# A change to a kernel

A Trainium2 kernel in raw Bass. Each change is traced through the code before it is run; then its result is given, and at the end why.

## The inputs

From the reference program:

~~~python
kernel_name = 'mk_decoder_preln_d1_seqx_r4_e86fe8'
~~~

The reference program's inputs, by name, type and shape:

~~~text
x: float32 [16, 256, 512]
fside_S2_0: float32 [256]
ctx_2048: float32 [16, 256, 512]
L0_attn_w_qkv: float32 [1536, 512]
L0_attn_w_proj: float32 [512, 512]
L0_xattn_k: float32 [32, 512]
L0_ffn_gate_w: float32 [512, 1536]
L0_ffn_up_w: float32 [512, 1536]
L0_ffn_down_w: float32 [1536, 512]
L0_ffn_gate_scale: float32 [1536]
L0_ffn_up_scale: float32 [1536]
L0_ffn_down_scale: float32 [512]
~~~

## The kernel

This version passes the check below. Parts that the changes do not touch are left out, as marked.

~~~python
from contextlib import ExitStack
import concourse.bass as bass
from concourse import mybir
F32 = mybir.dt.float32
F16 = mybir.dt.float16
BF16 = mybir.dt.bfloat16
I16 = mybir.dt.int16
I32 = mybir.dt.int32
ALU = mybir.AluOpType
ACT = mybir.ActivationFunctionType
AXIS = mybir.AxisListType
P = 128
# ... lines 13 to 22 left out
    def wait_ge(self, sem, value):
        if value > self.seen.get(sem, 0):
            self.eng.wait_ge(sem, value)
            self.seen[sem] = value
# ... lines 27 to 45 left out
def decoder_kernel(nc, x, skip, ctx_in, w_qkv, w_proj, k_turned, w_gate, w_up, w_down,
                   gate_scale, up_scale, down_scale, x1_dram, wq8_dram, out):
    V, S, G, T, Y = nc.vector, nc.scalar, nc.gpsimd, nc.tensor, nc.sync
    B, N, C = x.shape
    HEADS, D = 16, C // 16
    CB = C // P
    NT = N // P
    M_HEADS, M_POS = k_turned.shape[0], N // k_turned.shape[0]
    INNER = w_gate.shape[1]
    IB = INNER // P
    SCORE_SCALE = float(D) ** -0.5
    PAIRS = HEADS // 2
    HALVES = 2
    H_HEADS = HEADS // HALVES
    HP = PAIRS // HALVES
# ... lines 61 to 64 left out
    PIECE = 768
    PIECES = 2 * CB * INNER // PIECE
    NX, NPACK, NP = 8, 3, 3
    HIGH_ON_ACT = (1, 2, 3, 4, 5, 6, 7)
    with ExitStack() as ctx:
# ... lines 70 to 83 left out
        wmax = sb(ctx, "wmax", [P, 2, PIECES // 2], F32)
# ... lines 85 to 122 left out
        fw_pow = [q(f"fw_pow{i}", [P, PIECE], F32) for i in range(2)]
# ... lines 124 to 126 left out
        blockmax = [q(f"blockmax{i}", [P, PAIRS, 6], F32) for i in range(2)]
# ... lines 128 to 160 left out
        planes = q("planes", [P, 2, L], I16)
        vT = q("vT", [P, LB, MT], F32)
        kv_skip = q("kv_skip", [P, LB * B, M_POS], F32)
        g_skip = q("g_skip", [P, LB * B], F32)
        c_skip = q("c_skip", [P, LB, MT], F32)
        kv_all = [q(f"kv{i}", [P, LB, B, M_POS, M_POS], F32) for i in range(2)]
        kv = [kv_all[i // LB][:, i % LB] for i in range(2 * LB)]
        kv_sum = q("kv_sum", [P, B, M_POS, M_POS], F32)
        kv12 = q("kv12", [P, B, M_POS, M_POS], F32)
        shared = [q(f"shared{i}", [P, HALF], F32) for i in range(6)]
        toep_own = q("toep_own", [P, 3, P], F32)
        z = q("z", [P, HB, M_POS, M_POS], F32)
        oT = [q(f"oT{i}", [P, LB, MT], F32) for i in range(2)]
        fn = [q(f"fn{i}", [P, C], F32) for i in range(2)]
        fnh = q("fnh", [P, GROUP, C], F16)
        fnl = q("fnl", [P, GROUP, C], F16)
        fT = q("fT", [P, CB, 2, GN], F16)
        sil = [q(f"sil{i}", [P, GN], F32) for i in range(2)]
        fu = [q(f"fu{i}", [P, GN], F32) for i in range(2)]
        fuH = q("fuH", [P, IB, GN], F16)
        fuL = [q(f"fuL{i}", [P, GN], F16) for i in range(IB - 4)]
        with ExitStack() as down_prep:
            d_raw = [sb(down_prep, f"d_raw{i}", [P, C], F32) for i in range(2)]
            d_pow = [sb(down_prep, f"d_pow{i}", [P, C], F32) for i in range(2)]
        fuL += [q(f"fuL{i}", [P, GN], F16) for i in range(IB - 4, IB)]
        yo = [q(f"yo{i}", [P, C], F32) for i in range(2)]
        x1_head = x1_dram.rearrange("(b h i) c -> h b i c", h=M_HEADS, i=M_POS)
        out_head = out.rearrange("b (h i) c -> h b i c", h=M_HEADS)
        ctx_head = ctx_in.rearrange("b (h i) c -> h b i c", h=M_HEADS)
        const_done = signal("const_done")
        C_IDENT, C_BASE, C_MASKS, C_PART1, C_ONCE = 2, 8, 13, 17, 22
        tables_in = signal("tables_in")
        x_in, x1_out, x1_last = signals("x_in", 4), signals("x1_out", NX), signals("x1_last", NT)
        wraw_in = signals("wraw_in", 4)
        vec_step, act_step, pool_step = signal("vec_step"), signal("act_step"), signal("pool_step")
        stats_done, var_done, shift_done, xn_done = signal("stats"), signal("var"), signal("shift"), signal("xn")
        xmax_done, c_done, inv_done = signal("xmax"), signal("c"), signal("inv")
        xround_done, diag_done = signal("xround"), signal("diag")
        cbc_pe, cbc_done, xqT_pe, xqT_done = signal("cbc_pe"), signal("cbc"), signal("xqT_pe"), signal("xqT")
        wsum_dve, wsum_act, wtot_pe, wscale_done = signal("wsum_dve"), signal("wsum_act"), signal("wtot_pe"), signal("wscale")
        tern_dve, tern_act, wtr_pe = signal("tern_dve"), signal("tern_act"), signal("wtr_pe")
        wT_act, wT_dve = signal("wT_act"), signal("wT_dve")
        tab_pe, tab_done = signal("tab_pe"), signal("tab")
        qk_pe, qk_scaled, qk_high, qk_low = signal("qk_pe"), signal("qk_scaled"), signal("qk_high"), signal("qk_low")
        first_low = signal("first_low")
        packed = signals("packed", NPACK)
        v_pe, v_high, v_low = signal("v_pe"), signal("v_high"), signal("v_low")
        s_pe, max_done = signal("s_pe"), signal("max")
        negmax_done, mT_pe, mT_high, mT_low = signal("negmax"), signal("mT_pe"), signal("mT_high"), signal("mT_low")
        st_pe, exp_done = signal("st_pe"), signal("exp")
        high_act, high_dve, low_done = signal("p_high_act"), signal("p_high_dve"), signal("p_low")
        pv_pe, pv_out = signal("pv_pe"), signal("pv_out")
        o_mult, omax_done, ostep_done, oscale_done = signal("o_mult"), signal("omax"), signal("ostep"), signal("oscale")
        o_sum, o_round, c2_done = signal("o_sum"), signal("o_round"), signal("c2")
        oqT_pe, oqT_done = signal("oqT_pe"), signal("oqT")
        proj_pe, x1_done = signal("proj_pe"), signal("x1")
        fw_in, fw_stored = signals("fw_in", 2), signal("fw_stored")
        fw_mask, fw_pow_done, fw_scaled, fw_added, fw_taken = (signal("fw_mask"), signal("fw_pow"), signal("fw_scaled"),
                                                               signal("fw_added"), signal("fw_taken"))
        m_xin, m_cin, m_tin = signals("m_xin", GROUP), signal("m_cin"), signal("m_tin")
        m_xrows = signals("m_xrows", 2)
        m_toep, m_var, m_rstd, m_shift, m_v = (signal("m_toep"), signal("m_var"), signal("m_rstd"),
                                               signal("m_shift"), signal("m_v"))
        m_split, m_turned, m_ojoin, m_xsum = signal("m_split"), signal("m_turned"), signal("m_ojoin"), signal("m_xsum")
        m_ctr, m_cT, m_vtr, m_vT = signal("m_ctr"), signal("m_cT"), signal("m_vtr"), signal("m_vT")
        m_kvk, m_g, m_ck, m_oc = signal("m_kvk"), signal("m_g"), signal("m_ck"), signal("m_oc")
        m_kv, m_kvp, m_kvs = signal("m_kv"), signal("m_kvp"), signal("m_kvs")
        m_own, m_sh, m_shc = signal("m_own"), signal("m_sh"), signal("m_shc")
        m_y, m_zm, m_z, m_o, m_x2 = signal("m_y"), signal("m_zm"), signal("m_z"), signal("m_o"), signal("m_x2")
        gate_up_in = signal("gate_up_in")
        d_in = signals("d_in", 2)
        d_pow_done, d_added, d_taken = signal("d_pow"), signal("d_added"), signal("d_taken")
        mx_done, mall_done, bound_done = signal("mx"), signal("mall"), signal("bound")
        f_var, f_rstd, f_shift, f_n, f_nh, f_nl = (signal("f_var"), signal("f_rstd"), signal("f_shift"),
                                                   signal("f_n"), signal("f_nh"), signal("f_nl"))
        f_turned = signal("f_turned")
        f_tr, f_T, f_gu, f_silu, f_fuse = signal("f_tr"), signal("f_T"), signal("f_gu"), signal("f_silu"), signal("f_fuse")
        f_fh, f_fl, f_down, f_y, f_out = signal("f_fh"), signal("f_fl"), signal("f_down"), signal("f_y"), signal("f_out")
        f_stored = signals("f_stored", 2)
        PROB = HP + 2
# ... lines 241 to 247 stand in the diff
        NEXT_TURN_AT, NEXT_COPY_AT, NEXT_OUT_AT = (5, 6), (6, 7), 7
        def out_count(b, t):
# ... lines 250 to 256 stand in the diff
        def pair(t, lag):
            n = t - lag
            return n if 0 <= n < B * PAIRS else None
        def batches(t, begin, steps, first=0):
            for b in range(first, B):
                k = t - begin - b * PAIRS
# ... lines 263 to 269 stand in the diff
            at = (FIRST_V_SPLIT_AT if split else FIRST_V_AT) if b == 0 else (V_SPLIT_AT if split else V_AT)
            return at.index(k) if k in at else None
        def halves(t):
            for use in range(max(0, t // HP - 2), t // HP + 1):
# ... lines 274 to 284 stand in the diff
            if p in HIGH_ON_ACT:
                return high_act, b * len(HIGH_ON_ACT) + HIGH_ON_ACT.index(p) + 1
            other = [i for i in range(PAIRS) if i not in HIGH_ON_ACT]
            return high_dve, b * len(other) + other.index(p) + 1
        W_ORDER = (1, 0, 2, 3)
        def wT_by_act(i, ob):
            return i == 0 or (i >= 2 and ob % 2 == 0)
        def wT_copies(i, ob, by_act):
            done = W_ORDER[:W_ORDER.index(i)]
            return (sum(wT_by_act(j, o) == by_act for j in done for o in range(WB))
                    + sum(wT_by_act(i, o) == by_act for o in range(ob + 1)))
        def w_turned(i, ob):
            return WB * W_ORDER.index(i) + ob + 1
        def low_made(n):
            on_dve = len(FIRST_LOW_ON_DVE)
            if n in FIRST_LOW_ON_DVE:
                return first_low, FIRST_LOW_ON_DVE.index(n) + 1
            return qk_low, n + 1 - (on_dve if n >= 4 else 0)
        def turning(t):
            for i, at in ((2, V_WEIGHTS_AT), (3, PROJ_WEIGHTS_AT)):
                if t in at:
                    yield i, range(2 * at.index(t), 2 * at.index(t) + 2)
        def wT_ready(w, i):
            w.wait_ge(wT_act, wT_copies(i, WB - 1, True))
            w.wait_ge(wT_dve, wT_copies(i, WB - 1, False))
        def qk_groups(s):
            return s % 2, 2 * (s // 2)
        def wait_packed(w, b):
            w.wait_ge(packed[b % NPACK], 16 * 4 * R * (b // NPACK + 1))
        def projected(w):
            w.wait_ge(xqT_pe, 2 * B)
            w.wait_ge(cbc_pe, B)
            w.wait_ge(qk_scaled, 4 * B)
            w.wait_ge(qk_high, 4 * B)
            w.wait_ge(*low_made(4 * B - 1))
            w.wait_ge(v_pe, 2 * B)
            for b in range(B - NPACK, B):
                wait_packed(w, b)
        def scored(w):
            projected(w)
            w.wait_ge(s_pe, B * PAIRS)
            w.wait_ge(st_pe, B * PAIRS)
        def x1_stored_but_two(w):
            for b in range(B - NX, B - 2):
                w.wait_ge(x1_out[b % NX], 16 * (b // NX + 1))
        def x1_stored(w, t):
            x1_stored_but_two(w)
            w.wait_ge(x1_last[t], 32)
        def part1_done(w):
            for t in range(NT):
                x1_stored(w, t)
            for h in range(2):
                w.wait_ge(m_xrows[h], 32)
            w.wait_ge(fw_stored, 16 * PIECES)
            w.wait_ge(fw_pow_done, PIECES)
            w.wait_ge(fw_taken, PIECES)
        HEAD_STEPS = 2 * LB
        GROUP_STEPS = GROUP * HEAD_STEPS
        NORM_STEPS, UNITS, UNIT_STEPS = 7, 2 * IB + 2 * GROUP, 2 * IB + 2 * GROUP + 3
        GROUP_NORM_AT = GROUP_STEPS + 2
        UNIT_AT = GROUP_NORM_AT + NORM_STEPS
        MIX_STEPS = M_HEADS * HEAD_STEPS
        ALL_STEPS = UNIT_AT + (GROUPS - 1) * GROUP_STEPS + UNIT_STEPS
        DOWN_ORDER = [(t, half) for j in range(0, GROUP, 2) for half in range(2) for t in (j, j + 1)]
        DOWN_END = [2 * IB + DOWN_ORDER.index((t, 1)) for t in range(GROUP)]
        PREPARE_STEPS = 9
        SHARED_FROM, SHARED_STEPS, SHARED_ROWS = GROUP + 1, 6, (0, 2, 1, 3)
        def row_bank(n):
            if n < 2 * LB * GROUP:
                return (y_bank + gu_tiles + [shared_bank])[n % 6]
            return y_bank[n % 2]
        def n_shared(h, s):
            return SHARED_STEPS * (h - SHARED_FROM) + s + 1
        def row_of(h, s):
            return SHARED_ROWS[s // 2]
        SCALE_DOWN_AT = 20
        def groups(g, begin, steps):
            for gi in range(GROUPS):
                k = g - begin - gi * GROUP_STEPS
                if 0 <= k < steps:
# ... lines 365 to 400 left out
        def tensor_program(tensor):
# ... lines 402 to 454 left out
            def row_max(n):
                b, p = divmod(n, PAIRS)
# ... lines 457 to 474 left out
            def probabilities(n):
                b, p = divmod(n, PAIRS)
# ... lines 477 to 495 left out
            def weigh(n):
                b, p = divmod(n, PAIRS)
# ... lines 498 to 547 left out
            for t in STEPS:
# ... lines 549 to 557 left out
                for b, k in batches(t, FINISH, 14):
# ... lines 559 to 583 left out
                for b, k in batches(t, NORM_AT, LOAD_AHEAD + 11, 2):
                    for j in range(2):
                        if k == LOAD_AHEAD + X_TURN_AT[j]:
                            turn_xq(b, j)
                    if k == LOAD_AHEAD + 9:
# ... lines 589 to 593 left out
            w.wait_ge(max_done, B * PAIRS)
# ... lines 595 to 707 left out
        def vector_program(vector):
# ... lines 709 to 776 left out
            def split_v(b, t):
# ... lines 778 to 781 left out
                if b >= 3:
                    w.wait_ge(pv_pe, PAIRS * (b - 2))
# ... lines 784 to 789 left out
            def take_max(n):
                b, p = divmod(n, PAIRS)
# ... lines 792 to 806 left out
                nt, bank = nmT[use % 2], misc1.of["mT", use]
                w.wait_ge(mT_high, use + 1)
                V.tensor_tensor(nt[32:64, :], bank[0:32, 0:N], nt[0:32, :], ALU.subtract).then_inc(mT_low, 1)
            def high_part(n):
                w.wait_ge(exp_done, n + 1)
                if n >= NP:
                    w.wait_ge(pv_pe, n - NP + 1)
                V.tensor_copy(pH[n % NP][:], pT[n % NP][:]).then_inc(high_dve, 1)
            def finish(b, k):
                osmall = osmalls[b % 2]
                am, step, inv, c2 = (osmall[:, NT * j:NT * (j + 1)] for j in range(4))
                rl = osmall[:, 4 * NT:4 * NT + NT * HEADS].rearrange("p (t h) -> p t h", t=NT)
                if k == 0:
                    w.wait_ge(pv_out, PAIRS * (b + 1))
                    raw = oraw[b % 2]
                    V.reciprocal(rl, raw[:, :, :, D])
                    chain.step(V.tensor_tensor(raw[:, 0, :, 0:D], raw[:, 0, :, 0:D], raw[:, 0, :, VW:VW + D], ALU.add))
                elif k == 1:
                    chain.wait()
                    w.wait_ge(o_sum, b + 1)
                    if b > 0:
                        w.wait_ge(oqT_pe, 2 * b)
                    V.tensor_tensor(o_sb[:, :, 0:C].rearrange("p t (h d) -> p t h d", d=D), oraw[b % 2][:, :, :, 0:D], rl.unsqueeze(3).broadcast_to([P, NT, HEADS, D]),
                                    ALU.mult).then_inc(o_mult, 1)
                elif k == 2:
                    w.wait_ge(o_mult, b + 1)
                    if b >= 2:
                        w.wait_ge(ostep_done, b - 1)
                    V.tensor_reduce(out=am, in_=o_sb[:], op=ALU.max, axis=AXIS.X, apply_absolute_value=True).then_inc(omax_done, 1)
                elif k == 3:
                    w.wait_ge(ostep_done, b + 1)
                    V.reciprocal(inv, step).then_inc(oscale_done, 1)
                for t in range(NT):
                    if k == X1_AT[t] and b < B - 2:
                        w.wait_ge(c2_done, b + 1)
                        add_out(b, t)
            def add_out(b, t):
                xs, c2 = x_sb[b % NX], osmalls[b % 2][:, NT * 3:NT * 4]
                w.wait_ge(proj_pe, out_count(b, t))
                V.scalar_tensor_tensor(out=xs[:, t, :], in0=misc1.of["proj", b, t][:], scalar=c2[:, t:t + 1],
                                       in1=xs[:, t, :], op0=ALU.mult, op1=ALU.add).then_inc(x1_done, 1)
            def finish_last():
                b = B - 1
                osmall, raw = osmalls[b % 2], oraw[b % 2]
                am, step, inv, c2 = (osmall[:, NT * j:NT * (j + 1)] for j in range(4))
                rl = osmall[:, 4 * NT:4 * NT + NT * HEADS].rearrange("p (t h) -> p t h", t=NT)
                w.wait_ge(pv_out, PAIRS * B)
                chain.step(V.reciprocal(rl, raw[:, :, :, D]))
                chain.step(V.tensor_tensor(raw[:, 0, :, 0:D], raw[:, 0, :, 0:D], raw[:, 0, :, VW:VW + D], ALU.add))
                chain.wait()
                w.wait_ge(oqT_pe, 2 * b)
                w.wait_ge(ostep_done, b - 1)
                for t in range(NT):
                    if t == 1:
                        w.wait_ge(o_sum, B)
                    V.tensor_tensor(o_sb[:, t, 0:C].rearrange("p (h d) -> p h d", d=D), raw[:, t, :, 0:D],
                                    rl[:, t, :].unsqueeze(2).broadcast_to([P, HEADS, D]), ALU.mult).then_inc(o_mult, 1)
                    w.wait_ge(o_mult, b + t + 1)
                    V.tensor_reduce(out=am[:, t:t + 1], in_=o_sb[:, t, :], op=ALU.max, axis=AXIS.X,
                                    apply_absolute_value=True).then_inc(omax_done, 1)
                    if t == 0:
                        w.wait_ge(ostep_done, b + 1)
                        V.reciprocal(inv[:, 0:1], step[:, 0:1]).then_inc(oscale_done, 1)
                        w.wait_ge(c2_done, b)
                        add_out(b - 1, 0)
                w.wait_ge(ostep_done, b + 2)
                V.reciprocal(inv[:, 1:2], step[:, 1:2]).then_inc(oscale_done, 1)
                w.wait_ge(c2_done, b + 1)
                add_out(b, 0)
                add_out(b - 1, 1)
            def mask_piece(n):
                wT_ready(w, 3)
                w.wait_ge(fw_in[n % 2], 16 * (n // 2 + 1))
                if n >= 2:
                    w.wait_ge(fw_taken, n - 1)
                V.tensor_scalar(fw_pow[n % 2][:].bitcast(I32), fw_raw[n % 2][:].bitcast(I32), EXPONENT, None,
                                ALU.bitwise_and).then_inc(fw_mask, 1)
            def clamp_piece(n):
                m, at = divmod(n, PIECES // 2)
                w.wait_ge(fw_mask, n + 1)
# ... lines 887 to 892 stand in the diff
                V.tensor_reduce(out=mx[:, 2:4], in_=cols[:, 0:2 * IB].rearrange("p (m b) -> p m b", m=2), op=ALU.max,
                                axis=AXIS.X, apply_absolute_value=True).then_inc(mx_done, 1)
            stats_in(0)
            w.wait_ge(tab_pe, 1)
            V.tensor_copy(cols[:], misc1.of["tab"][:, 0:2 * IB]).then_inc(tab_done, 1)
            magnitude(0, WB, 0)
            max_in(0)
            magnitude(2, WB // 2, 2)
            scale_in(0)
            weight_scale(4, 3, 0, 0)
            ternary(1)
            chain.step(V.tensor_tensor(ws[:, 4:5], ws[:, 0:1], ws[:, 0:1], ALU.mult))
            chain.wait()
            V.tensor_scalar(ws[:, 4:5], ws[:, 4:5], SCORE_SCALE, None, ALU.mult).then_inc(wscale_done, 1)
            copy_weights(1)
            stats_in(1)
            chain.step(V.tensor_scalar(o_sb[:, :, C], ones[:, 0:NT], ws[:, 1:2], EPS, ALU.mult, ALU.mult))
            for g2 in range(4):
                scale_qk(0, g2)
            for g2 in FIRST_LOW_ON_DVE:
                low_first(g2)
            max_in(1)
            scale_in(1)
            stats_in(2)
            magnitude(3, WB, 4)
            for t in STEPS:
                if (n := pair(t, 1)) is not None:
                    take_max(n)
                for use, k in halves(t):
                    if k == 0:
                        join_max(use)
                for i, blocks in turning(t - 1):
                    copy_weights(i, blocks)
                if t == OUT_SCALE_AT:
                    ternary(2)
                if t == OUT_SCALE_AT + 1:
                    weight_scale(1, 1, 2, 1)
                    w.wait_ge(wscale_done, 3)
                    chain.step(V.tensor_tensor(ws[:, 5:6], ws[:, 0:1], ws[:, 2:3], ALU.mult))
                if (n := pair(t, HIGH)) is not None and n % PAIRS not in HIGH_ON_ACT:
                    high_part(n)
                for b, k in batches(t, FINISH, 14):
                    if b < B - 1:
                        finish(b, k)
                    elif k == 0:
                        finish_last()
                for b, k in project_steps(t):
                    if 1 <= k < 5:
                        scale_qk(b, k - 1)
                    if (i := v_step(b, k, True)) is not None:
                        split_v(b, i)
                for b, k in batches(t, NORM_AT, LOAD_AHEAD + 11, 2):
                    if k == LOAD_AHEAD and b > 2:
                        stats_in(b)
                    elif k == LOAD_AHEAD + 4:
                        max_in(b)
                    elif k == LOAD_AHEAD + 5:
                        scale_in(b)
                for use, k in halves(t):
                    if k == 1:
                        low_max(use)
                if (n := piece(t, MASK_AT)) is not None:
                    mask_piece(n)
                if (n := piece(t, CLAMP_AT)) is not None:
                    clamp_piece(n)
                if t == WEIGHT_BOUND_AT:
                    weight_bound()
            scored(w)
            def prepare(h, k):
                xs, sm = x_grp[h // GROUP % 3][:, h % GROUP, :], mstat[h % 2]
                mean, var, rstd, opposite = (sm[:, 6 + j:7 + j] for j in range(4))
                if k == 0:
                    w.wait_ge(m_xin[h % GROUP], 16 * (h // GROUP + 1))
                    if h < 2:
                        w.wait_ge(m_xrows[h], 32)
                    else:
                        w.wait_ge(m_v, h - 1)
                    chain.step(V.bn_stats(sm[:, 0:6], xs))
                    chain.wait()
                    chain.step(V.bn_aggr(sm[:, 6:8], sm[:, 0:6]))
# ... lines 973 to 1111 left out
        def scalar_program(scalar):
# ... lines 1113 to 1200 left out
            def weighed(n):
                b, p = divmod(n, PAIRS)
# ... lines 1203 to 1251 left out
            def scale_piece(n):
                w.wait_ge(fw_pow_done, n + 1)
# ... lines 1254 to 1295 left out
            for t in STEPS:
# ... lines 1297 to 1305 left out
                if (n := pair(t, HIGH)) is not None and n % PAIRS in HIGH_ON_ACT:
                    high_part(n)
                for b, k in batches(t, FINISH, 14):
# ... lines 1309 to 1315 left out
                for b, k in batches(t, NORM_AT, LOAD_AHEAD + 11, 2):
                    if k == LOAD_AHEAD + 1:
                        moments(b)
                    if k == LOAD_AHEAD + 3:
                        normalise(b)
                    if k == LOAD_AHEAD + 5:
                        step_in(b)
                    for i in range(NT):
                        if k == LOAD_AHEAD + X_ROUND_AT[i]:
                            round_in(b, i)
                    if k == LOAD_AHEAD + 8:
                        diagonal(b)
                    for j in range(2):
                        if k == LOAD_AHEAD + X_COPY_AT[j]:
                            copy_xqT(b, j)
                    if k == LOAD_AHEAD + 10:
# ... lines 1332 to 1335 left out
                if (n := piece(t, FACTOR_AT)) is not None:
# ... lines 1337 to 1465 left out
        def gpsimd_program(gpsimd):
# ... lines 1467 to 1520 left out
            def sum_parts(b):
                raw = oraw[b % 2]
                w.wait_ge(pv_out, PAIRS * (b + 1))
# ... lines 1524 to 1539 left out
            for t in STEPS:
                if (n := pair(t, LOW)) is not None:
                    low_part(n)
                for b, k in batches(t, FINISH, 1):
# ... lines 1544 to 1547 left out
                for b, k in batches(t, NORM_AT, LOAD_AHEAD + 11, 2):
                    if k == LOAD_AHEAD + 2:
                        power_in(b)
                if (n := piece(t, ADD_AT)) is not None:
                    add_piece(n)
                if (n := piece(t, TAKE_AT)) is not None:
# ... lines 1554 to 1687 left out
        def sync_program(sync):
# ... lines 1689 to 1693 left out
            def pack_qk(b):
# ... lines 1695 to 1700 left out
                if b >= NPACK:
                    w.wait_ge(st_pe, PAIRS * (b - NPACK + 1))
# ... lines 1703 to 1714 left out
            def load_piece(n):
                if n >= PIECES:
                    return
                m, at = divmod(n, PIECES // 2)
# ... lines 1719 to 1723 left out
            def store_piece(n):
                m, at = divmod(n, PIECES // 2)
# ... lines 1726 to 1747 left out
            for t in STEPS:
                for b, k in batches(t, FINISH, 14):
# ... lines 1750 to 1754 left out
                for b, k in batches(t, NORM_AT, LOAD_AHEAD + 11, 4):
# ... lines 1756 to 1760 left out
                if (n := piece(t, STORE_AT)) is not None:
# ... lines 1762 to 1881 left out
~~~

## The check

Each version is built for the chip and then run in the instruction-level simulator with its race detector on. The run must end, and the outputs must be finite and agree with the reference within bounds. A version can fail by a data race, a semaphore race, a deadlock, NaN or inf, wrong values, a read of memory that it has not written, or a refusal by the build. The simulator fills memory that was never written with NaN and refuses most reads of bytes that still belong to an earlier tile. The race detector takes semaphore waits and drains, with what follows from them, as order. Queue order serves between TensorE's matmuls and transposes, except in the row-tile case below; on another engine it does not order a compute instruction's write after an earlier compute instruction's read, whatever the distance. It also counts as data races, when nothing orders them, two engines on one PSUM bank and 32-partition quadrant, reads included; two matmuls from different row tiles of one tiling mode into one bank and quadrant; and two Pool instructions in which different Q7 cores both read or both write the same 16 partitions, the cores being counted from each operand's start partition. A wait on an engine's compute instruction covers its earlier compute instructions. Most reads of SBUF or PSUM bytes last written under another tensor's name are refused, padding included.

## Change 1, to the kernel above

~~~diff
--- before.py
+++ after.py
@@ -241,7 +241,7 @@
         EXP, HIGH, LOW, WEIGH, WEIGHED = (PROB + i for i in (1, 2, 3, 4, 5))
         FINISH = WEIGHED + PAIRS
         LOAD_AHEAD = 3
-        NORM_AT, PROJECT_AT = -2 * PAIRS - 8 - LOAD_AHEAD, -PAIRS - 5
+        NORM_AT, PROJECT_AT = -2 * PAIRS - 10 - LOAD_AHEAD, -PAIRS - 7
         PREFETCH_AT, PREFETCHED_AT = B * PAIRS - 2, B * PAIRS + PROB
         STEPS = range(PROJECT_AT, B * PAIRS + FINISH + 5)
         OUT_ROUND_AT, OUT_TURN_AT, OUT_COPY_AT, OUT_AT, X1_AT = (4, 5), (6, 7), (7, 8), (10, 11), (11, 12)
@@ -250,7 +250,7 @@
             return 2 * b + t + 1 if b < B - 2 else 2 * (B - 2) + 2 * t + b - (B - 2) + 1
         X_ROUND_AT, X_TURN_AT, X_COPY_AT = (6, 7), (8, 9), (9, 10)
         V_AT, V_SPLIT_AT = (13, 15), (14, 16)
-        FIRST_V_AT, FIRST_V_SPLIT_AT = (17, 19), (18, 20)
+        FIRST_V_AT, FIRST_V_SPLIT_AT = (18, 19), (19, 20)
         V_WEIGHTS_AT, PROJ_WEIGHTS_AT, LOAD_PIECES_AT = (1, 2), (3, 5), 6
         OUT_SCALE_AT, OUT_SIGN_AT = -1, 1
         FIRST_LOW_ON_DVE = (2, 3)
@@ -263,7 +263,7 @@
                 if 0 <= k < steps:
                     yield b, k
         def project_steps(t):
-            for b, k in batches(t, PROJECT_AT, PAIRS + 13):
+            for b, k in batches(t, PROJECT_AT, PAIRS + 15):
                 if b > 0 or k >= PAIRS:
                     yield b, k
         def v_step(b, k, split):
@@ -274,11 +274,11 @@
                 k = t - (use + 1) * HP
                 if 0 <= k < 4 and use < HALVES * B:
                     yield use, k
-        MASK_AT, CLAMP_AT, FACTOR_AT, ADD_AT, TAKE_AT, STORE_AT = 2, 3, 4, 11, 12, 13
+        MASK_AT, CLAMP_AT, FACTOR_AT, ADD_AT, TAKE_AT, STORE_AT = 0, 1, 2, 9, 10, 11
         WEIGHT_BOUND_AT, REDUCE_AT = (PIECES - 1) * PAIRS + CLAMP_AT + 1, (B - 1) * PAIRS + FINISH + 1
         def piece(t, at):
             n, k = divmod(t - at, PAIRS)
-            return n if k == (0 if n else 6) and 0 <= n < PIECES else None
+            return n if k == (0 if n else 7) and 0 <= n < PIECES else None
         wq8 = wq8_dram.rearrange("m n p c -> m (n p c)").rearrange("m (n p c) -> m n p c", p=P, c=PIECE)
         def high_done(n):
             b, p = divmod(n, PAIRS)
@@ -887,6 +887,7 @@
                 V.tensor_scalar(fw_pow[n % 2][:], fw_pow[n % 2][:], FP8_MIN_NORMAL, None, ALU.max, ALU.max,
                                 accum_out=wmax[:, m, at:at + 1]).then_inc(fw_pow_done, 1)
             def weight_bound():
+                w.wait_ge(fw_pow_done, PIECES)
                 chain.step(V.tensor_reduce(out=mx[:, 0:2], in_=wmax[:], op=ALU.max, axis=AXIS.X))
                 w.wait_ge(tab_done, 1)
                 chain.wait()
~~~

### Trace

1. Hunks in order.
 - `NORM_AT` -27 to -29 and `PROJECT_AT` -13 to -15 (PAIRS=8, HP=4, PROB=6), so `STEPS` starts at -15. This moves x_sb, the qk buffers, `packed` and the misc banks.
 - `FIRST_V_AT` becomes (18,19), with splits (19,20).
 - `project_steps` covers 23 steps.
 - Piece offsets become 0,1,2,9,10,11. Piece 0 sits at offset 7. This touches fw_raw, fw_pow, `fw_*` and wmax.
 - `weight_bound` gains a wait on `fw_pow_done`.

2. Does the loop start still cover batch 2's normalising? For b=2, k = t+29-16, so t=-15 gives k=-2. The old loop gave -13+27-16 = -2. No stage is cut off. For b=0, projection passes `k >= PAIRS` from t=-7, and the first V steps at k=18,19,20 lie inside 23.

3. V times. Batch 0: matmul at t=3,4, split at 4,5. Batch b: k=13,15 gives 8b-2 and 8b, split at 8b-1 and 8b+1. The first weigh of b is at 8b+10, so V comes well ahead. Is the V weight ready at t=3? Turns are at 1,2, and `turning(t - 1)` has copies at 2,3. VectorE at step 3 first does `take_max(2)`, which needs the score of pair 2 and nothing from the V matmul. The copy can finish, then V runs. The counts in `wT_ready` for i=2 stop at i=2, so the turn of i=3 at t=3 is not required.

4. V buffer reuse: `if b >= 3: w.wait_ge(pv_pe, PAIRS * (b - 2))`. For b=3 the count is 8: pair 7 is weighed at 7+10=17, and the split is at 23. The wait names the old reader and is met earlier.

5. x slots, NX=8. The load stage begins at 8b-29. The x1 add of b-8 is at latest 8(b-8)+19+12 = 8b-33. The margin shrinks from 6 to 4 steps and stays positive. Stats at 8b-26, power at 8b-24, max at 8b-22 and scale at 8b-21 keep their relative order.

6. Packing waits `st_pe >= PAIRS * (b - NPACK + 1)`. For b=3, 8 pairs: pair 7's transposed score is near 7+6=13. Scaling of b=3 is at 10..13, so packing follows it. No later scaling is needed for that wait.

7. Pieces: mask at 7, 8, 16, 24...; clamp at 8, 9, 17; factor at 9, 10, 18; add at 16, 17, 25; take at 17, 18, 26; store at 18, 19, 27. `mask_piece(0)` at 7 waits `wT_ready(w, 3)`, whose copies are at 4 and 6. That closes.

8. Piece 2 is the tight one. VectorE at step 16 waits `fw_taken >= 1`, made by GpSimd at step 17. Does GpSimd reach it without VectorE passing step 16's mask? GpSimd step 17 starts with `low_part(8)` (LOW=9). Pair 8 has p=0, not in `HIGH_ON_ACT`, so VectorE makes its high part at t=16 (HIGH=8). In the loop `high_part(n)` stands before `mask_piece(n)`, so it is already issued. Its exp is ScalarE's step 15. Its `pv_pe` wait is 8-3+1=6, pair 5 at TensorE step 15. `power_in(5)` at step 16 rests on stats at VectorE step 14. `add_piece(1)` at 17 rests on clamp 1 at step 9. The first `sum_parts` is at 19. No visible edge returns to VectorE behind the mask.

9. The same mask waits `fw_in[0] >= 32`, the load of piece 2. If it follows store 0, that is sync step 18, two steps ahead. Before it on sync: the x load of b=6 is at 19, output stores start after 29, pack of b=4 is after its scaling at 18..21. Pack of b=3 uses scaling at 13. No cycle shows; the exact load line is left out. Later pieces: mask n at 8n against store n-2 at 8n-5, already behind.

10. fw_pow overwrite: mask n waits take n-2, which comes after clamp, factor and add. Clamp waits `fw_mask`, n+1. Both buffers are covered by semaphores.

11. `weight_bound` at 8(PIECES-1)+2, one step after the last clamp at 8(PIECES-1)+1. It reads wmax, written by `accum_out`. The Trainium skill states that the pipeline flush does not make a same-engine read after write safe. The new wait reaches exactly PIECES increments, all issued earlier, so it both closes the read and cannot hang.

12. PSUM: misc uses shift phase. xq turns move to 8b-18 and 8b-17; first V now shares step 3 with a projection-weight turn. The bank assignment and its waits are in left-out lines. If V waited on that turn's bank, VectorE's copy at step 4 stands after `take_max(3)` and `join_max`, before its `scale_qk`, and needs no V result.

13. Weighing: no fault is certain in the printed lines. The riskiest new access is piece 2's mask at step 16, closed by `w.wait_ge(fw_taken, n - 1)` with `high_part` issued first. The wmax read is closed by the added wait. The remaining risk is a bank cycle or an implicit same-engine order in unseen lines. The forecast is a pass.

Verdict before the run: it passes the check (chance of passing: 75 in 100).

### Result

The version passed the check. It also gave the right result on a Trainium2 chip.

## Why change 1 passed

A near version failed with a data race:

~~~text
RaceCondition: Single-core race (core 0)
READ(wmax) without proper synchronization with prior op WRITE(wmax) which is DVE instruction #622, but this READ is only synchronized with DVE instructions through #620.
Prior Instruction I-11367 : DVE TensorScalarPtr wait:S[fw_mask]>=16 out=[dt.float32@fw_pow1_set:[[768, 128], [1, 768]], dt.float32@wmax_set+15:[[16, 128], [1, 1]]] in=[dt.float32@fw_pow1_set:[[768, 128], [1, 768]], 0.015625] op0=AluOpType.max reverse0=False op1=AluOpType.max reverse1=False apply_transpose=False is_tensor_scalar_addr=False is_scalar_tensor_tensor=False is_tensor_tensor_scan=False negate_second_output=False  update:S[fw_pow]++1
[cut]
~~~

From that version to this one:

~~~diff
--- before.py
+++ after.py
@@ -275,9 +275,9 @@
                 if 0 <= k < 4 and use < HALVES * B:
                     yield use, k
-        MASK_AT, CLAMP_AT, FACTOR_AT, ADD_AT, TAKE_AT, STORE_AT = 8, 9, 10, 17, 18, 19
+        MASK_AT, CLAMP_AT, FACTOR_AT, ADD_AT, TAKE_AT, STORE_AT = 0, 1, 2, 9, 10, 11
         WEIGHT_BOUND_AT, REDUCE_AT = (PIECES - 1) * PAIRS + CLAMP_AT + 1, (B - 1) * PAIRS + FINISH + 1
         def piece(t, at):
             n, k = divmod(t - at, PAIRS)
-            return n if k == 0 and 0 <= n < PIECES else None
+            return n if k == (0 if n else 7) and 0 <= n < PIECES else None
         wq8 = wq8_dram.rearrange("m n p c -> m (n p c)").rearrange("m (n p c) -> m n p c", p=P, c=PIECE)
         def high_done(n):
@@ -888,4 +888,5 @@
                                 accum_out=wmax[:, m, at:at + 1]).then_inc(fw_pow_done, 1)
             def weight_bound():
+                w.wait_ge(fw_pow_done, PIECES)
                 chain.step(V.tensor_reduce(out=mx[:, 0:2], in_=wmax[:], op=ALU.max, axis=AXIS.X))
                 w.wait_ge(tab_done, 1)
~~~

The place most easily broken is `weight_bound`. It reads all of `wmax` at step 15*8+2 = 122, one step after clamp 15 writes `wmax+15` through `accum_out` at 121. Both run on VectorE, and the VectorE skill page states that the DRAIN does not make a same-engine read after write safe. The added `w.wait_ge(fw_pow_done, PIECES)` waits for the 16th increment, which that clamp itself posts.

The near version lacks this wait. Its clamp 15 falls at 129 and its bound at 130. The message names that pair: the write to `wmax_set+15` is #622, while the read is ordered only through #620. Its offsets differ too, so the run does not isolate the wait. Whether the new offsets alone would race is not run.

In the kernel before the change, with clamp at 123 and bound at 124, there was no direct wait. Another wait that VectorE made between the two likely covered the clamp; the printed lines do not settle which.

The early schedule holds as well. Mask 2 at step 16 needs `fw_taken` 1 from step 17, and `high_part(8)` is issued before that mask, so `low_part(8)` is not blocked behind it.

The trace in hindsight. Step 11 decided it: the bound at 122, the clamp at 121, the skill's rule and the new wait. Step 8 closed the main deadlock risk with the right order inside the VectorE loop. Steps 9 and 12 rested on left-out lines: the load of piece 2 against store 0, and the misc bank waits. The pass shows no deadlock and no reported race there in the simulator; the separate chip run gave the right result. Step 13 ranked mask 2 above the `wmax` read, though the near version's message shows the latter to be the one that broke.

To carry over. When a software-pipelined stage moves in time, check each same-engine reader of an `accum_out` result for a wait reaching the last writer's own increment, since neighbouring instructions that happened to order it may be gone.
